# A change to a kernel

A Trainium2 kernel in raw Bass. Each change is traced through the code before it is run; then its result is given, and at the end why.

## The inputs

From the reference program:

~~~python
kernel_name = 'mk_adaln_attn_ffn_d1_seqx_r8_3b5f33'
~~~

The reference program's inputs, by name, type and shape:

~~~text
x: float32 [32, 128, 128]
cond_512: float32 [32, 64]
L0_cond_weight: float32 [128, 128]
L0_cond_bias: float32 [128]
L0_cond_affine_w: float32 [128, 64]
L0_cond_affine_b: float32 [128]
L0_attn_Wq: float32 [128, 1024]
L0_attn_Wk: float32 [128, 256]
L0_attn_Wv: float32 [128, 256]
L0_attn_Wpost: float32 [1024, 128]
L0_cond2_k_aff_w: float32 [128, 64]
L0_cond2_k_aff_b: float32 [128]
L0_cond2_k_w: float32 [128, 128]
L0_cond2_k_b: float32 [128]
L0_cond2_o_aff_w: float32 [128, 64]
L0_cond2_o_aff_b: float32 [128]
L0_cond2_o_w: float32 [128, 128]
L0_cond2_o_b: float32 [128]
L0_ffn_gate_w: float32 [8, 128]
L0_ffn_W1: float32 [8, 128, 128]
L0_ffn_b1: float32 [8, 128]
L0_ffn_W2: float32 [8, 128, 128]
L0_ffn_b2: float32 [8, 128]
~~~

## The kernel

This version passes the check below. Parts that the changes do not touch are left out, as marked.

~~~python
from contextlib import ExitStack
import numpy as np
import concourse.bass as bass
from concourse import mybir
F32 = mybir.dt.float32
BF16 = mybir.dt.bfloat16
I32 = mybir.dt.int32
ALU = mybir.AluOpType
ACT = mybir.ActivationFunctionType
AX = mybir.AxisListType
P = 128
BATCH = 32
TOKENS = BATCH * P
COND = 64
GROUPS, HPG, KEY = 4, 4, 64
HEADS = GROUPS * HPG
CHUNKS = HEADS * KEY // P
MH, MD = 16, 8
SHIFTS = MH // 2 + 1
EXPERTS = 8
CAP = int(1.25 * TOKENS / EXPERTS)
QUAD = 4
QUADS = BATCH // QUAD
CLAMP = 256.0
EPS = 1e-8
KEY_SCALE = 1.0 / KEY ** 0.5
MIX_SCALE = 1.0 / MD ** 0.5
EARLY, RECENT = range(BATCH - QUAD), range(BATCH - QUAD, BATCH)
LOOP_FROM, LOOP_TO = 4, BATCH - 2
def build(nc, xT, condT, aff_wT, aff_b, mod_wT, mod_b, wq, wk, wv, wpost, gate_wT,
          w1, b1T, w2, b2, out):
    ctx = ExitStack()
    with ctx:
        def sb(name, shape, dt=F32):
            return ctx.enter_context(nc.sbuf_tensor(name, shape, dt))
        def pb(name, shape, dt=F32):
            return ctx.enter_context(nc.psum_tensor(name, shape, dt))
        def sem(name):
            return ctx.enter_context(nc.semaphore(name))
        x_all = sb("x_all", [P, TOKENS])
        tok_all = sb("tok_all", [P, TOKENS])
        acc_all = sb("acc_all", [P, BATCH, P])
        logits = sb("logits", [P, BATCH, EXPERTS])
        ident = sb("ident", [P, P])
        ones = sb("ones", [P, P])
        pick = sb("pick", [P, HEADS, P], BF16)
        cond_sb = sb("cond_sb", [COND, BATCH])
        affw_sb = sb("affw_sb", [COND, 3, P])
        affb_sb = sb("affb_sb", [P, 3])
        modw_sb = sb("modw_sb", [P, 3, P])
        modb_sb = sb("modb_sb", [P, 3])
        wq_sb = sb("wq_sb", [P, HEADS * KEY])
# ... lines 53 to 65 left out
        root = sb("root", [P, 3, BATCH])
        inv_root = sb("inv_root", [P, 3, BATCH])
        newton = sb("newton", [P, 3, BATCH])
        xs = sb("xs", [P, 2, P])
        y_raw = sb("y_raw", [P, P])
        yT = sb("yT", [P, P])
        qT = sb("qT", [P, 2, CHUNKS, P])
        q16 = sb("q16", [P, 2, CHUNKS, P], BF16)
        k_pad = sb("k_pad", [P, 2, GROUPS, 2, P])
        k16 = sb("k16", [P, 2, GROUPS, 2, P], BF16)
        v1 = sb("v1", [P, 2, GROUPS, KEY + 1])
        row_max = sb("row_max", [P, P])
        neg_max = sb("neg_max", [P, P], BF16)
        prob = sb("prob", [P, 2, HPG, P])
        recip_den = sb("recip_den", [P, 2, HPG])
        att = sb("att", [P, HEADS, KEY])
        attT = sb("attT", [P, CHUNKS, P])
        x1s = sb("x1s", [P, P])
        kxT = sb("kxT", [P, P])
        kx2 = sb("kx2", [P, 2, 2 * P])
        pair = sb("pair", [P, SHIFTS, P])
        score = sb("score", [P, MH, 2 * MH])
# ... lines 88 to 121 left out
        bank_s = pb("bank_s", [P, HPG, P])
        bank_t = [pb(f"bank_t{i}", [P, HPG, P]) for i in range(2)]
        bank_a = [pb(f"bank_a{i}", [P, 512]) for i in range(2)]
        misc = [pb(f"misc{i}", [P, QUAD, P]) for i in range(3)]
# ... lines 126 to 128 left out
        def att_bank(g):
            return bank_a[g % 2][:, 0:HPG * (KEY + 1)].rearrange("p (w e) -> p w e", e=KEY + 1)
# ... lines 131 to 134 left out
        s_const, s_blank, s_zero = sem("const"), sem("blank"), sem("zero")
        s_style_mm, s_style, s_sq, s_power_mm = sem("style_mm"), sem("style"), sem("sq"), sem("power_mm")
        s_power, s_root, s_demod = sem("power"), sem("root"), sem("demod")
        s_xs, s_y_mm, s_y_raw, s_yT, s_xy = sem("xs"), sem("y_mm"), sem("y_raw"), sem("yT"), sem("xy")
        s_q_mm, s_q, s_kv_mm, s_k, s_v = sem("q_mm"), sem("q"), sem("kv_mm"), sem("k"), sem("v")
        s_q16, s_k16 = sem("q16"), sem("k16")
        s_s_mm, s_max, s_t_mm, s_prob = sem("s_mm"), sem("max"), sem("t_mm"), sem("prob")
        s_av_mm, s_rden, s_att = sem("av_mm"), sem("rden"), sem("att")
        s_neg_mm, s_neg = sem("neg_mm"), sem("neg")
        s_attT_mm, s_attT = sem("attT_mm"), sem("attT")
        s_post_mm, s_x1T, s_x1s, s_kx_mm, s_kxT = sem("post_mm"), sem("x1T"), sem("x1s"), sem("kx_mm"), sem("kxT")
        s_kxn_mm, s_kx2, s_x1n_mm, s_x1n = sem("kxn_mm"), sem("kx2"), sem("x1n_mm"), sem("x1n")
        s_pair, s_score, s_twice, s_mirror = sem("pair"), sem("score"), sem("twice"), sem("mirror")
        s_hmax, s_shifted, s_weight = sem("hmax"), sem("shifted"), sem("weight")
        s_hden, s_hrden, s_lo, s_hi = sem("hden"), sem("hrden"), sem("lo"), sem("hi")
        s_msum, s_mix, s_mixT_mm, s_mixT = sem("msum"), sem("mix"), sem("mixT_mm"), sem("mixT")
# ... lines 151 to 157 left out
        ROUTE_STEPS = {}
        def n(b):
            return b + 1
        def need(eng, s, v):
            if not (isinstance(v, int) and v <= 0):
                eng.wait_ge(s, v)
        def has(b):
            return not isinstance(b, int) or 0 <= b < BATCH
        def bank_users(bank, s):
            a, c, h, d = s + 1, s - 1, s - 2, s - 3
            return ((("q0", a, [(s_q, 2 * a + 1)]), ("q1", a, [(s_q, 2 * a + 2)]),
                     ("kv", a, [(s_v, n(a)), (s_k, 4 * n(a))]), ("y", a + 1, [(s_y_raw, n(a + 1))])),
                    (("att0", c, [(s_attT, 2 * c + 1)]), ("neg", s, [(s_neg, n(s))]), ("kx", c, [(s_kxT, n(c))]),
                     ("kxn", c, [(s_kx2, n(c))]), ("o", d, [(s_tok, n(d))])),
                    (("att1", c, [(s_attT, 2 * c + 2)]), ("post", c, [(s_x1T, n(c))]), ("mix", d, [(s_mixT, n(d))])))[bank]
        def bank_free(eng, bank, s, use):
            now = bank_users(bank, s)
            at = [u[0] for u in now].index(use)
            for _, b, readers in (*reversed(now[:at]), *reversed(bank_users(bank, s - 1))):
                if has(b):
                    for sm, v in readers:
                        eng.wait_ge(sm, v)
                    return
        def slots(eng, slot):
            for s in range(-2, LOOP_FROM):
                slot(s, s % 2)
            with eng.Fori(LOOP_FROM // 2, LOOP_TO // 2) as two:
                slot(two * 2, 0)
                slot(two * 2 + 1, 1)
            for s in range(LOOP_TO, BATCH + 3):
                slot(s, s % 2)
        def s_is(s, number):
            return isinstance(s, int) and s == number
        def late(s):
            return isinstance(s, int) and s > BATCH
        def col(b):
            return bass.ds(b * P, P)
        block = ctx.enter_context(nc.Block())
        @block.vector
        def _(dve):
            V = nc.vector
            V.memset(ones[:, :], 1.0).then_inc(s_zero, 1)
            V.memset(b2_rows[:, :, :], 0.0).then_inc(s_zero, 1)
            V.memset(k_pad[:, :, :, :, :], 0.0).then_inc(s_zero, 1)
            V.memset(v1[:, :, :, :], 1.0).then_inc(s_zero, 1)
            V.memset(row_max[:, :], 0.0).then_inc(s_zero, 1)
            dve.wait_ge(s_ld_modw, 16)
            V.tensor_tensor(modw_sq[:, :, :], modw_sb[:, :, :], modw_sb[:, :, :], ALU.mult).then_inc(s_sq, 1)
            dve.wait_ge(s_style, 3)
            V.tensor_tensor(style_sq[:, :, :], style[:, :, :], style[:, :, :], ALU.mult).then_inc(s_sq, 1)
            dve.wait_ge(s_power_mm, 1)
            V.tensor_scalar(power[:, :, :], misc[1][:, 0, 0:3 * BATCH].rearrange("p (m b) -> p m b", m=3),
# ... lines 210 to 212 left out
            dve.wait_ge(s_demod, 1)
            V.tensor_tensor(newton[:, :, :], inv_root[:, :, :], inv_root[:, :, :], ALU.mult).then_inc(s_demod, 1)
            dve.wait_ge(s_demod, 2)
            V.tensor_tensor(newton[:, :, :], newton[:, :, :], power[:, :, :], ALU.mult).then_inc(s_demod, 1)
            dve.wait_ge(s_demod, 3)
            V.tensor_scalar(newton[:, :, :], newton[:, :, :], -0.5, 1.5, ALU.mult, ALU.add).then_inc(s_demod, 1)
            dve.wait_ge(s_demod, 4)
            V.tensor_tensor(demod[:, :, :], newton[:, :, :], inv_root[:, :, :], ALU.mult).then_inc(s_demod, 1)
            dve.wait_ge(s_zero, 5)
            def group_max(s, g):
                dve.wait_ge(s_s_mm, 4 * s + g + 1)
                need(dve, s_neg_mm, n(s - 1))
                V.tensor_reduce(row_max[:, HPG * g:HPG * (g + 1)], bank_s[:, :, :], AX.X,
                                ALU.max).then_inc(s_max, 1)
            def invert(s, g):
                dve.wait_ge(s_av_mm, 4 * s + g + 1)
                need(dve, s_att, 4 * s + g - 1)
                V.reciprocal(recip_den[:, g % 2, :].unsqueeze(2), att_bank(g)[:, :, KEY:KEY + 1]).then_inc(s_rden, 1)
            def normalise(s, g):
                need(dve, s_attT_mm, 2 * n(s - 1))
                dve.wait_ge(s_rden, 4 * s + g + 1)
                V.tensor_tensor(att[:, HPG * g:HPG * (g + 1), :], att_bank(g)[:, :, 0:KEY],
                                recip_den[:, g % 2, :].unsqueeze(2).to_broadcast([P, HPG, KEY]),
                                ALU.mult).then_inc(s_att, 1)
            steps = [0]
            def step(ins):
                steps[0] += 1
                ins.then_inc(s_rt, 1)
                dve.wait_ge(s_rt, steps[0])
                return steps[0]
            def over_e(t):
                return t.unsqueeze(2).to_broadcast([P, t.shape[1], EXPERTS])
            def over_t(t, tiles=range(BATCH)):
                return t[:, :].unsqueeze(1).to_broadcast([P, len(tiles), EXPERTS])
            def part(t, tiles):
                return t[:, tiles[0]:tiles[-1] + 1]
            def first_choice(tiles):
                lg, rs, cd, fi = (part(t, tiles) for t in (logits, rest, cand, first))
                top, key_ = part(r_max, tiles), part(r_key, tiles)
                step(V.tensor_reduce(top, lg, AX.X, ALU.max))
                ROUTE_STEPS["exp", tiles[0]] = step(V.tensor_tensor(rs, lg, over_e(top), ALU.subtract))
                step(V.scalar_tensor_tensor(out=cd, in0=rs, scalar=0.0, in1=over_t(rank8, tiles),
                                            op0=ALU.is_equal, op1=ALU.mult))
                step(V.tensor_reduce(key_, cd, AX.X, ALU.max))
                step(V.tensor_tensor(fi, over_t(rank8, tiles), over_e(key_), ALU.is_equal))
            def second_choice(tiles, exps):
                rs, cd, fi, ch, gt = (part(t, tiles) for t in (rest, cand, first, chosen, gates))
                top, key_ = part(r_max, tiles), part(r_key, tiles)
                dve.wait_ge(s_rt_exp, exps)
                step(V.scalar_tensor_tensor(out=rs, in0=fi, scalar=-2.0, in1=gt, op0=ALU.mult, op1=ALU.add))
                step(V.tensor_reduce(top, rs, AX.X, ALU.max))
                step(V.tensor_tensor(cd, rs, over_e(top), ALU.is_equal))
                step(V.tensor_tensor(cd, cd, over_t(rank8, tiles), ALU.mult))
                step(V.tensor_reduce(key_, cd, AX.X, ALU.max))
                step(V.tensor_tensor(ch, over_t(rank8, tiles), over_e(key_), ALU.is_equal))
                step(V.tensor_tensor(ch, ch, fi, ALU.add))
            def slot(s, j):
                a, c, h, d = s + 1, s - 1, s - 2, s - 3
                A, B, C, H, D = has(a), has(s), has(c), has(h), has(d)
                ja, jc, jh, jd = 1 - j, 1 - j, j, 1 - j
                if A:
                    dve.wait_ge(s_yT, n(a))
                    V.tensor_tensor(x_all[:, col(a)], x_all[:, col(a)], yT[:, :], ALU.add).then_inc(s_xy, 1)
                if D:
                    dve.wait_ge(s_weight, n(d))
                    need(dve, s_mix, n(d - 1))
                    V.tensor_tensor(mix_lo[:, :, :].rearrange("p r (h e) -> p r h e", e=MD),
                                    weight[:, jd, 0:MH // 2, :].unsqueeze(3).to_broadcast([P, MH // 2, MH, MD]),
                                    bass.AP(kx2, jd * 2 * P, [[4 * P, P], [MD, MH // 2], [MD, MH], [1, MD]]),
                                    ALU.mult).then_inc(s_lo, 1)
                if B:
                    group_max(s, 3)
                if D:
                    V.tensor_reduce(h_den[:, :], weight[:, jd, :, :].rearrange("p r h -> p h r"), AX.X,
                                    ALU.add).then_inc(s_hden, 1)
                    dve.wait_ge(s_lo, 4 * d + 1)
                    V.tensor_tensor(mix_lo[:, 0:4, :], mix_lo[:, 0:4, :], mix_lo[:, 4:8, :], ALU.add).then_inc(s_lo, 1)
                if C:
# ... lines 291 to 300 left out
                def mixed():
                    if D:
                        dve.wait_ge(s_lo, 4 * d + 4)
                        dve.wait_ge(s_hi, 4 * d + 4)
                        V.tensor_tensor(mix_sum[:, :], mix_lo[:, 0, :], mix_hi[:, 0, :], ALU.add).then_inc(s_msum, 1)
                        dve.wait_ge(s_hrden, n(d))
                        dve.wait_ge(s_msum, n(d))
                        need(dve, s_mixT_mm, n(d - 1))
                        V.tensor_tensor(mix[:, :].rearrange("p (h e) -> p h e", e=MD),
                                        mix_sum[:, :].rearrange("p (h e) -> p h e", e=MD),
                                        h_rden[:, :].unsqueeze(2).to_broadcast([P, MH, MD]), ALU.mult).then_inc(s_mix, 1)
                def head_scores():
                    if H:
                        dve.wait_ge(s_pair, n(h))
                        need(dve, s_shifted, n(h - 1))
                        V.tensor_reduce(score[:, 0:SHIFTS, 0:MH], pair[:, :, :].rearrange("p r (h e) -> p r h e", e=MD),
                                        AX.X, ALU.add).then_inc(s_score, 1)
                    if H:
                        dve.wait_ge(s_score, n(h))
                        V.tensor_copy(score[:, 1:MH // 2, MH:2 * MH], score[:, 1:MH // 2, 0:MH]).then_inc(s_twice, 1)
                    if H:
                        dve.wait_ge(s_twice, n(h))
                        top = MH // 2 - 1
                        V.tensor_copy(score[:, SHIFTS:MH, 0:MH],
                                      bass.AP(score, top * (2 * MH - 1) + MH,
                                              [[2 * MH * MH, P], [-(2 * MH - 1), top], [1, MH]])).then_inc(s_mirror, 1)
                    if H:
                        dve.wait_ge(s_mirror, n(h))
                        V.tensor_reduce(h_max[:, :], score[:, :, 0:MH].rearrange("p r h -> p h r"), AX.X,
                                        ALU.max).then_inc(s_hmax, 1)
                    if H:
                        dve.wait_ge(s_hmax, n(h))
                        need(dve, s_weight, n(h - 1))
                        V.tensor_tensor(shifted[:, :, :], score[:, :, 0:MH],
                                        h_max[:, :].unsqueeze(1).to_broadcast([P, MH, MH]),
                                        ALU.subtract).then_inc(s_shifted, 1)
                if s_is(s, BATCH + 2):
                    dve.wait_ge(s_log, 1)
                    dve.wait_ge(s_const, 3)
                    first_choice(EARLY)
                if late(s):
                    head_scores()
                    mixed()
                    if s == BATCH + 2:
                        second_choice(EARLY, 1)
                else:
                    mixed()
                    head_scores()
                if A:
                    dve.wait_ge(s_k, 4 * n(a))
                    need(dve, s_s_mm, 4 * n(a - 2))
                    V.tensor_copy(k16[:, ja, :, :, :], k_pad[:, ja, :, :, :]).then_inc(s_k16, 1)
                if B:
                    invert(s, 0)
                if B:
                    normalise(s, 0)
                if B:
                    invert(s, 1)
# ... lines 359 to 372 left out
                if has(a + 1):
                    dve.wait_ge(s_y_raw, n(a + 1))
                    need(dve, s_kv_mm, n(a))
                    need(dve, s_xy, n(a))
# ... lines 377 to 414 left out
            with dve.Fori(0, runs) as k:
                with dve.Fori(0, QUADS // 2) as two:
                    q = two * 2
                    for i in range(2):
                        dve.wait_ge(s_gate_now, k + 1)
                        dve.wait_ge(s_e_mm, k * QUADS + q + i + 1)
                        for t in range(QUAD):
# ... lines 422 to 424 left out
                            V.scalar_tensor_tensor(out=row, in0=bank_e[i][:, t, :], scalar=gate, in1=row,
                                                   op0=ALU.mult, op1=ALU.add).then_inc(s_e, 1)
        @block.sync
        def _(sp):
            for t, src in ((cond_sb[:, :], condT), (affw_sb[:, :, :], aff_wT), (affb_sb[:, :], aff_b),
                           (modb_sb[:, :], mod_b)):
                sp.dma_start(t, src).then_inc(s_ld_mod, 16)
            sp.dma_start(modw_sb[:, :, :], mod_wT).then_inc(s_ld_modw, 16)
            half = TOKENS // 2
            sp.dma_start(x_all[:, 0:QUAD * P], xT[:, 0:QUAD * P]).then_inc(s_ld_x0, 16)
            sp.dma_start(wk_sb[:, :], wk).then_inc(s_ld_qkv, 16)
            sp.dma_start(wv_sb[:, :], wv).then_inc(s_ld_qkv, 16)
            sp.dma_start(wq_sb[:, :], wq).then_inc(s_ld_qkv, 16)
            sp.dma_start(x_all[:, QUAD * P:half], xT[:, QUAD * P:half]).then_inc(s_ld_x, 16)
            sp.dma_start(x_all[:, half:TOKENS], xT[:, half:TOKENS]).then_inc(s_ld_x, 16)
            sp.dma_start(wpost_sb[:, :, :], wpost.rearrange("(c k) n -> k c n", k=P)).then_inc(s_ld_post, 16)
            sp.dma_start(gate_sb[:, :], gate_wT).then_inc(s_ld_post, 16)
            sp.dma_start(w1_sb[:, :, :], w1.rearrange("e h f -> h e f")).then_inc(s_ld_ffn, 16)
            sp.dma_start(w2_sb[:, :, :], w2.rearrange("e h f -> h e f")).then_inc(s_ld_ffn, 16)
            sp.dma_start(b1_sb[:, :], b1T).then_inc(s_ld_ffn, 16)
            sp.wait_ge(s_zero, 2)
            for i in range(P // EXPERTS):
                sp.dma_start(b2_rows[i * EXPERTS:(i + 1) * EXPERTS, i, :], b2).then_inc(s_ld_ffn, 16)
            sp.wait_ge(s_rt, ROUTE_STEPS["n"])
            before_last = sp.value_load(n_run[0:1, 1:2], min_val=1, max_val=EXPERTS - 1)
            for q in range(QUADS):
                sp.wait_ge(s_e, before_last * (QUADS * QUAD) + (q + 3) * QUAD)
                sp.dma_start(out[q * QUAD * P:(q + 1) * QUAD * P, :].rearrange("(t p) c -> p t c", p=P),
                             acc_all[:, q * QUAD:(q + 1) * QUAD, :]).then_inc(s_out, 16)
            sp.wait_ge(s_out, 16 * QUADS)
        @block.tensor
        def _(pe):
            mm = nc.tensor.matmul
            pe.wait_ge(s_ld_mod, 64)
            for m in range(3):
                last = mm(misc[0][:, 0, m * BATCH:(m + 1) * BATCH], affw_sb[:, m, :], cond_sb[:, :],
                          start=(m == 0), stop=True, skip_group_check=True)
            last.then_inc(s_style_mm, 1)
            pe.wait_ge(s_sq, 2)
            for m in range(3):
                last = mm(misc[1][:, 0, m * BATCH:(m + 1) * BATCH], modw_sq[:, m, :], style_sq[:, m, :],
                          start=(m == 0), stop=True, skip_group_check=True)
            last.then_inc(s_power_mm, 1)
            pe.wait_ge(s_power, 1)
            pe.wait_ge(s_const, 2)
            pe.wait_ge(s_ld_qkv, 48)
            def scores(s, j, g):
                need(pe, s_max, 4 * s + g)
                for i in range(2):
                    last = mm(bank_s[:, 2 * i:2 * i + 2, :], q16[:, j, 2 * g + i, :],
                              k16[:, j, g, :, :], start=(i == 0), stop=True, skip_group_check=True)
                last.then_inc(s_s_mm, 1)
            def scores_t(s, j, g):
                need(pe, s_prob, 4 * s + g - 1)
                for par in range(2):
                    mm(bank_t[g % 2][:, par:HPG:2, :], k_pad[:, j, g, par, :],
                       qT[:, j, 2 * g:2 * g + 2, :], start=(par == 0), stop=False, skip_group_check=True)
                for w in range(HPG):
                    last = mm(bank_t[g % 2][:, w, :], pick[:, HPG * g + w, :], neg_max[:, :],
                              start=False, stop=True, skip_group_check=True)
                last.then_inc(s_t_mm, 1)
            def attend(s, j, g):
                pe.wait_ge(s_prob, 4 * s + g + 1)
                need(pe, s_att, 4 * s + g - 1)
                for w in range(HPG):
                    last = mm(att_bank(g)[:, w, :], prob[:, g % 2, w, :], v1[:, j, g, :],
                              start=(w == 0), stop=True, skip_group_check=True)
                last.then_inc(s_av_mm, 1)
            def queries(b, half):
                for c in range(4 * half, 4 * half + 4):
                    last = mm(misc[0][:, c % 4, :], wq_sb[:, c * P:(c + 1) * P], yT[:, :],
                              start=(c % 4 == 0), stop=True, skip_group_check=True)
                last.then_inc(s_q_mm, 1)
            def att_transpose(b, half):
                pe.wait_ge(s_att, 4 * b + 2 * half + 2)
                for c in range(4 * half, 4 * half + 4):
                    last = nc.tensor.transpose(misc[1 + half][:, c % 4, :],
                                               att[:, 2 * c:2 * c + 2, :].rearrange("p h e -> p (h e)"),
                                               ident[:, :])
                last.then_inc(s_attT_mm, 1)
            half_early = len(EARLY) // 2
            def gate_logits(tiles):
                bank = bank_s if tiles[0] in EARLY else misc[0]
                pe.wait_ge(s_tok, tiles[-1] + 1)
                for b in tiles:
                    last = mm(bank[:, :, :].rearrange("p w f -> p (w f)")[:, b * EXPERTS:(b + 1) * EXPERTS],
                              tok_all[:, col(b)], gate_sb[:, :], start=(b in (EARLY[0], RECENT[0])), stop=True, skip_group_check=True)
                last.then_inc(s_log_mm, 1)
            def x1_transpose(quads):
                pe.wait_ge(s_x1T, BATCH)
                for q in quads:
                    need(pe, s_x1n, q - 3)
                    for t in range(QUAD):
                        last = nc.tensor.transpose(bank_x[q % 4][:, t, :], x_all[:, col(q * QUAD + t)], ident[:, :])
                    last.then_inc(s_x1n_mm, 1)
            def slot(s, j):
                a, c, h, d = s + 1, s - 1, s - 2, s - 3
                A, B, C, H, D = has(a), has(s), has(c), has(h), has(d)
# ... lines 523 to 527 left out
                if C:
                    bank_free(pe, 1, s, "att0")
                    att_transpose(c, 0)
                if C:
                    bank_free(pe, 2, s, "att1")
                    att_transpose(c, 1)
                if A:
                    pe.wait_ge(s_yT, n(a))
                    queries(a, 0)
                if B:
                    scores(s, j, 3)
                if C:
                    if isinstance(s, int) and c == 0:
                        pe.wait_ge(s_ld_post, 32)
                    pe.wait_ge(s_attT, 2 * n(c))
                    for k in range(CHUNKS):
                        last = mm(misc[2][:, 0, :], wpost_sb[:, k, :], attT[:, k, :],
                                  start=(k == 0), stop=(k == CHUNKS - 1))
                    last.then_inc(s_post_mm, 1)
                if B:
                    bank_free(pe, 1, s, "neg")
                    pe.wait_ge(s_max, 4 * s + 4)
                    nc.tensor.transpose(misc[1][:, 0, :], row_max[:, :], ident[:, :]).then_inc(s_neg_mm, 1)
                if A:
                    bank_free(pe, 0, s, "q1")
                    queries(a, 1)
                if B:
                    pe.wait_ge(s_neg, n(s))
                    scores_t(s, j, 0)
                if C:
                    bank_free(pe, 1, s, "kx")
                    pe.wait_ge(s_x1s, n(c))
                    mm(misc[1][:, 0, :], modw_sb[:, 1, :], x1s[:, :], start=True, stop=True).then_inc(s_kx_mm, 1)
                if B:
                    scores_t(s, j, 1)
                if C:
                    pe.wait_ge(s_kxT, n(c))
                    nc.tensor.transpose(misc[1][:, 0, :], kxT[:, :], ident[:, :]).then_inc(s_kxn_mm, 1)
                if D:
                    bank_free(pe, 2, s, "mix")
                    pe.wait_ge(s_mix, n(d))
                    nc.tensor.transpose(misc[2][:, 0, :], mix[:, :], ident[:, :]).then_inc(s_mixT_mm, 1)
                if A:
                    bank_free(pe, 0, s, "kv")
# ... lines 572 to 574 left out
                    mm(misc[0][:, 2:4, :].rearrange("p a f -> p (a f)"), yT[:, :], wv_sb[:, :], start=False,
                       stop=True, skip_group_check=True).then_inc(s_kv_mm, 1)
                if B:
                    attend(s, j, 0)
                if D:
                    bank_free(pe, 1, s, "o")
                    pe.wait_ge(s_mixT, n(d))
                    mm(misc[1][:, 0, :], modw_sb[:, 2, :], mixT[:, :], start=True, stop=True).then_inc(s_o_mm, 1)
                if B:
                    scores_t(s, j, 2)
                if B:
                    attend(s, j, 1)
                if A:
                    pe.wait_ge(s_q16, n(a))
                    pe.wait_ge(s_k16, n(a))
                    scores(a, ja, 0)
                if B:
# ... lines 592 to 598 left out
                if has(a + 1):
                    bank_free(pe, 0, s, "y")
                    pe.wait_ge(s_xs, n(a + 1))
                    mm(misc[0][:, 0, :], modw_sb[:, 0, :], xs[:, j, :], start=True, stop=True).then_inc(s_y_mm, 1)
                if A:
# ... lines 604 to 623 left out
            for q in range(QUADS):
                need(pe, s_b2, q - len(bank_b) + 1)
                i = q * QUAD
                mm(bank_b[q % len(bank_b)], gatesT[:, i // 16, :],
                   b2_rows[:, i % 16:i % 16 + QUAD, :],
                   start=True, stop=True).then_inc(s_b2_mm, 1)
            def hidden(q, i):
                mm(bank_t[i][:, :, :], w1_now[:, :], tok_all[:, bass.ds(q * QUAD * P, QUAD * P)],
                   start=True, stop=True).then_inc(s_h_mm, 1)
            def output(k, q, i):
                pe.wait_ge(s_w2_now, k + 1)
                pe.wait_ge(s_h, k * QUADS + q + 1)
                pe.wait_ge(s_e, (k * QUADS + q + 1) * QUAD)
                for t in range(QUAD):
                    last = mm(bank_e[i][:, t, :], hT[:, i, t * P:(t + 1) * P],
                              w2_run[:, bass.ds(k, 1), :].rearrange("p a f -> p (a f)"),
                              start=(t == 0), stop=True, skip_group_check=True)
                last.then_inc(s_e_mm, 1)
            pe.wait_ge(s_tok, BATCH)
            pe.wait_ge(s_rt, ROUTE_STEPS["n"])
# ... lines 644 to 658 left out
        def _(act):
            def f(out_, in_, func=ACT.Copy, **kw):
                return nc.scalar.activation(out_, in_, func, **kw)
# ... lines 662 to 664 left out
            for m in range(3):
                f(style[:, m, :], misc[0][:, 0, m * BATCH:(m + 1) * BATCH], ACT.Identity,
                  bias=affb_sb[:, m:m + 1], scale=gains[m]).then_inc(s_style, 1)
            act.wait_ge(s_power, 1)
            f(root[:, :, :], power[:, :, :], ACT.Sqrt).then_inc(s_root, 1)
            act.wait_ge(s_demod, 5)
            act.wait_ge(s_zero, 5)
            def exp_scores(s, g):
                act.wait_ge(s_t_mm, 4 * s + g + 1)
                need(act, s_av_mm, 4 * s + g - 1)
                f(prob[:, g % 2, :, :], bank_t[g % 2][:, :, :], ACT.Exp, scale=KEY_SCALE).then_inc(s_prob, 1)
            def copy_q(b, j, half):
                act.wait_ge(s_q_mm, 2 * b + half + 1)
                need(act, s_t_mm, 4 * n(b - 2))
                need(act, s_q16, n(b - 2))
                f(qT[:, j, 4 * half:4 * half + 4, :], misc[0][:, :, :]).then_inc(s_q, 1)
            def copy_att(b, half):
                need(act, s_post_mm, n(b - 1))
                act.wait_ge(s_attT_mm, 2 * b + half + 1)
                f(attT[:, 4 * half:4 * half + 4, :], misc[1 + half][:, :, :]).then_inc(s_attT, 1)
            def route_exp(tiles):
                act.wait_ge(s_rt, ROUTE_STEPS["exp", tiles[0]])
                f(gates[:, tiles[0]:tiles[-1] + 1, :], rest[:, tiles[0]:tiles[-1] + 1, :], ACT.Exp).then_inc(s_rt_exp, 1)
            def copy_logits(tiles, products):
                act.wait_ge(s_log_mm, products)
                bank = bank_s if tiles[0] in EARLY else misc[0]
                cols = slice(tiles[0] * EXPERTS, (tiles[-1] + 1) * EXPERTS)
                f(logits[:, tiles[0]:tiles[-1] + 1, :].rearrange("p t e -> p (t e)"),
                  bank[:, :, :].rearrange("p w f -> p (w f)")[:, cols]).then_inc(s_log, 1)
            def copy_x1(quads):
                for q in quads:
                    act.wait_ge(s_x1n_mm, q + 1)
                    f(acc_all[:, q * QUAD:(q + 1) * QUAD, :], bank_x[q % 4]).then_inc(s_x1n, 1)
            def slot(s, j):
                a, c, h, d = s + 1, s - 1, s - 2, s - 3
                A, B, C, H, D = has(a), has(s), has(c), has(h), has(d)
                ja, jc, jh, jd = 1 - j, 1 - j, j, 1 - j
                def head_weights():
                    if H:
                        act.wait_ge(s_shifted, n(h))
                        need(act, s_mix, n(h - 2))
                        need(act, s_hi, 4 * n(h - 2))
                        f(weight[:, jh, :, :], shifted[:, :, :], ACT.Exp, scale=MIX_SCALE).then_inc(s_weight, 1)
                if s_is(s, BATCH + 2):
                    copy_logits(EARLY, 2)
# ... lines 710 to 713 left out
                    copy_att(c, 0)
                    copy_att(c, 1)
                if A:
                    copy_q(a, ja, 0)
                if B:
                    act.wait_ge(s_neg_mm, n(s))
                    need(act, s_t_mm, 4 * n(s - 1))
                    f(neg_max[:, :], misc[1][:, 0, :], scale=-1.0).then_inc(s_neg, 1)
                if C:
                    act.wait_ge(s_x1T, n(c))
                    need(act, s_kx_mm, n(c - 1))
                    act.wait_ge(s_demod, 5)
                    f(x1s[:, :], x_all[:, col(c)], scale=style[:, 1, bass.ds(c, 1)]).then_inc(s_x1s, 1)
                if A:
                    copy_q(a, ja, 1)
                if B:
                    exp_scores(s, 0)
                if C:
                    act.wait_ge(s_kx_mm, n(c))
                    need(act, s_kxn_mm, n(c - 1))
                    act.wait_ge(s_demod, 5)
                    f(kxT[:, :], misc[1][:, 0, :], ACT.Identity, scale=demod[:, 1, bass.ds(c, 1)],
                      bias=modb_sb[:, 1:2]).then_inc(s_kxT, 1)
                if B:
                    exp_scores(s, 1)
                if C:
# ... lines 740 to 742 left out
                    f(kx2[:, jc, :].rearrange("p (r f) -> p r f", r=2),
                      misc[1][:, 0:1, :].to_broadcast([P, 2, P])).then_inc(s_kx2, 1)
                if D:
                    act.wait_ge(s_mixT_mm, n(d))
                    need(act, s_o_mm, n(d - 1))
                    act.wait_ge(s_style, 3)
                    f(mixT[:, :], misc[2][:, 0, :], scale=style[:, 2, bass.ds(d, 1)]).then_inc(s_mixT, 1)
                if A:
                    act.wait_ge(s_kv_mm, n(a))
                    need(act, s_t_mm, 4 * n(a - 2))
                    need(act, s_k16, n(a - 2))
                    for src in range(2):
                        for par in range(2):
                            f(k_pad[par * KEY:(par + 1) * KEY, ja, src:GROUPS:2, par, :],
                              misc[0][src * KEY:(src + 1) * KEY, 0:2, :]).then_inc(s_k, 1)
                if A:
                    act.wait_ge(s_q, 2 * n(a))
                    need(act, s_s_mm, 4 * n(a - 2))
                    f(q16[:, ja, :, :], qT[:, ja, :, :]).then_inc(s_q16, 1)
                if not late(s):
                    head_weights()
                if A:
                    need(act, s_av_mm, 4 * n(a - 2))
                    f(v1[:, ja, :, 0:KEY],
                      misc[0][:, 2:4, :].rearrange("p a (g e) -> p (a g) e", e=KEY)).then_inc(s_v, 1)
                if B:
                    exp_scores(s, 2)
# ... lines 770 to 776 left out
                if has(a + 1):
# ... lines 778 to 780 left out
                    f(y_raw[:, :], misc[0][:, 0, :], ACT.Identity, scale=demod[:, 0, bass.ds(a + 1, 1)],
                      bias=modb_sb[:, 0:1]).then_inc(s_y_raw, 1)
                if s_is(s, BATCH + 2):
                    copy_logits(RECENT, 4)
# ... lines 785 to 789 left out
            def set_expert(k, e):
                f(gate_run[:, bass.ds(k, 1), :].rearrange("p a t -> p (a t)"),
                  gates[:, :, bass.ds(e, 1)].rearrange("p t a -> p (t a)")).then_inc(s_gate_now, 1)
                f(w2_run[:, bass.ds(k, 1), :], w2_sb[:, bass.ds(e, 1), :]).then_inc(s_w2_now, 1)
            def set_hidden(e):
                f(b1_now[:, :], b1_sb[:, bass.ds(e, 1)]).then_inc(s_b1, 1)
                f(w1_now[:, :], w1_sb[:, bass.ds(e, 1), :].rearrange("p a f -> p (a f)")).then_inc(s_w1, 1)
            def relu(count, i):
                act.wait_ge(s_h_mm, count)
                f(hT[:, i, :], bank_t[i][:, :, :].rearrange("p t f -> p (t f)"), ACT.Relu,
                  bias=b1_now[:, :]).then_inc(s_h, 1)
# ... lines 801 to 819 left out
                for i in range(2):
                    relu(k * QUADS + (QUADS + 1 + i), i)
        @block.gpsimd
        def _(pool):
            G = nc.gpsimd
            G.memset(ident[:, :], 0.0).then_inc(s_blank, 1)
            G.memset(pick[:, :, :], 0.0).then_inc(s_blank, 1)
            pool.wait_ge(s_blank, 2)
            G.affine_select(out=ident[:, :], in_=ident[:, :], compare_op=ALU.not_equal, fill=1.0, base=0,
                            pattern=[[-1, P]], channel_multiplier=1).then_inc(s_const, 1)
            G.affine_select(out=pick[:, :, :], in_=pick[:, :, :], compare_op=ALU.not_equal, fill=1.0, base=0,
                            pattern=[[-1, HEADS], [0, P]], channel_multiplier=1).then_inc(s_const, 1)
            pool.wait_ge(s_style, 3)
            def slot(s, j):
                a, c, h, d = s + 1, s - 1, s - 2, s - 3
                A, B, C, H, D = has(a), has(s), has(c), has(h), has(d)
                ja, jc, jh, jd = 1 - j, 1 - j, j, 1 - j
                def xs_of(b, jb):
                    need(pool, s_y_mm, n(b - 2))
                    pool.wait_ge(s_style, 3)
                    G.tensor_tensor(xs[:, jb, :], x_all[:, col(b)],
                                    style[:, 0, bass.ds(b, 1)].to_broadcast([P, P]), ALU.mult).then_inc(s_xs, 1)
                if D:
                    pool.wait_ge(s_weight, n(d))
                    need(pool, s_msum, n(d - 1))
                    G.tensor_tensor(mix_hi[:, :, :].rearrange("p r (h e) -> p r h e", e=MD),
                                    weight[:, jd, MH // 2:MH, :].unsqueeze(3).to_broadcast([P, MH // 2, MH, MD]),
                                    bass.AP(kx2, jd * 2 * P + MD * MH // 2,
                                            [[4 * P, P], [MD, MH // 2], [MD, MH], [1, MD]]),
                                    ALU.mult).then_inc(s_hi, 1)
                    for i, r in enumerate((4, 2, 1)):
                        pool.wait_ge(s_hi, 4 * d + i + 1)
                        G.tensor_tensor(mix_hi[:, 0:r, :], mix_hi[:, 0:r, :], mix_hi[:, r:2 * r, :],
                                        ALU.add).then_inc(s_hi, 1)
                if C:
                    pool.wait_ge(s_kx2, n(c))
                    need(pool, s_score, n(c - 1))
                    G.tensor_tensor(pair[:, :, :],
                                    bass.AP(kx2, jc * 2 * P, [[4 * P, P], [0, SHIFTS], [1, P]]),
                                    bass.AP(kx2, jc * 2 * P, [[4 * P, P], [MD, SHIFTS], [1, P]]),
                                    ALU.mult).then_inc(s_pair, 1)
                if isinstance(s, int) and s == -2:
                    pool.wait_ge(s_ld_x0, 16)
                if isinstance(s, int) and s + 2 == QUAD:
                    pool.wait_ge(s_ld_x, 32)
                if has(s + 2):
                    xs_of(s + 2, j)
                if isinstance(s, int) and s == 0:
                    for e in range(EXPERTS):
                        G.memset(index8[:, e:e + 1], float(e))
                        last = G.memset(rank8[:, e:e + 1], float(EXPERTS - e))
                    last.then_inc(s_const, 1)
            slots(pool, slot)
_INS = ("xT", "condT", "aff_wT", "aff_b", "mod_wT", "mod_b", "wq", "wk", "wv", "wpost", "gate_wT",
        "w1", "b1T", "w2", "b2")
def kernel(x, cond_512, L0_cond_weight, L0_cond_bias, L0_cond_affine_w, L0_cond_affine_b, L0_attn_Wq,
           L0_attn_Wk, L0_attn_Wv, L0_attn_Wpost, L0_cond2_k_aff_w, L0_cond2_k_aff_b, L0_cond2_k_w,
           L0_cond2_k_b, L0_cond2_o_aff_w, L0_cond2_o_aff_b, L0_cond2_o_w, L0_cond2_o_b, L0_ffn_gate_w,
           L0_ffn_W1, L0_ffn_b1, L0_ffn_W2, L0_ffn_b2):
# ... lines 879 to 893 left out
    ins = [nc.dram_tensor(f"in_{k}", arrays[k].shape, mybir.dt.from_np(arrays[k].dtype),
                          kind="ExternalInput").ap() for k in _INS]
    out = nc.dram_tensor("out", (TOKENS, P), F32, kind="ExternalOutput").ap()
# ... lines 897 to 900 left out
~~~

## The check

Each version is built for the chip and then run in the instruction-level simulator with its race detector on. The run must end, and the outputs must be finite and agree with the reference within bounds. A version can fail by a data race, a semaphore race, a deadlock, NaN or inf, wrong values, a read of memory that it has not written, or a refusal by the build. The simulator fills memory that was never written with NaN and refuses most reads of bytes that still belong to an earlier tile.

## Change 1, to the kernel above

~~~diff
--- before.py
+++ after.py
@@ -43,7 +43,7 @@
         logits = sb("logits", [P, BATCH, EXPERTS])
         ident = sb("ident", [P, P])
         ones = sb("ones", [P, P])
-        pick = sb("pick", [P, HEADS, P], BF16)
+        own_head = sb("own_head", [P, HEADS])
         cond_sb = sb("cond_sb", [COND, BATCH])
         affw_sb = sb("affw_sb", [COND, 3, P])
         affb_sb = sb("affb_sb", [P, 3])
@@ -69,13 +69,13 @@
         xs = sb("xs", [P, 2, P])
         y_raw = sb("y_raw", [P, P])
         yT = sb("yT", [P, P])
-        qT = sb("qT", [P, 2, CHUNKS, P])
-        q16 = sb("q16", [P, 2, CHUNKS, P], BF16)
-        k_pad = sb("k_pad", [P, 2, GROUPS, 2, P])
-        k16 = sb("k16", [P, 2, GROUPS, 2, P], BF16)
+        qT = sb("qT", [P, 2, HEADS, P])
+        q16 = sb("q16", [P, 2, HEADS, P], BF16)
+        k_one = sb("k_one", [P, 2, GROUPS, P])
+        k16 = sb("k16", [P, 2, GROUPS, P], BF16)
         v1 = sb("v1", [P, 2, GROUPS, KEY + 1])
         row_max = sb("row_max", [P, P])
-        neg_max = sb("neg_max", [P, P], BF16)
+        neg_max = sb("neg_max", [P, P])
         prob = sb("prob", [P, 2, HPG, P])
         recip_den = sb("recip_den", [P, 2, HPG])
         att = sb("att", [P, HEADS, KEY])
@@ -141,6 +141,7 @@
         s_s_mm, s_max, s_t_mm, s_prob = sem("s_mm"), sem("max"), sem("t_mm"), sem("prob")
         s_av_mm, s_rden, s_att = sem("av_mm"), sem("rden"), sem("att")
         s_neg_mm, s_neg = sem("neg_mm"), sem("neg")
+        s_own = sem("own")
         s_attT_mm, s_attT = sem("attT_mm"), sem("attT")
         s_post_mm, s_x1T, s_x1s, s_kx_mm, s_kxT = sem("post_mm"), sem("x1T"), sem("x1s"), sem("kx_mm"), sem("kxT")
         s_kxn_mm, s_kx2, s_x1n_mm, s_x1n = sem("kxn_mm"), sem("kx2"), sem("x1n_mm"), sem("x1n")
@@ -165,8 +166,8 @@
             return not isinstance(b, int) or 0 <= b < BATCH
         def bank_users(bank, s):
             a, c, h, d = s + 1, s - 1, s - 2, s - 3
-            return ((("q0", a, [(s_q, 2 * a + 1)]), ("q1", a, [(s_q, 2 * a + 2)]),
-                     ("kv", a, [(s_v, n(a)), (s_k, 4 * n(a))]), ("y", a + 1, [(s_y_raw, n(a + 1))])),
+            return ((("q0", a, [(s_q, 4 * a + 2)]), ("q1", a, [(s_q, 4 * a + 4)]),
+                     ("kv", a, [(s_v, n(a)), (s_k, 2 * n(a))]), ("y", a + 1, [(s_y_raw, n(a + 1))])),
                     (("att0", c, [(s_attT, 2 * c + 1)]), ("neg", s, [(s_neg, n(s))]), ("kx", c, [(s_kxT, n(c))]),
                      ("kxn", c, [(s_kx2, n(c))]), ("o", d, [(s_tok, n(d))])),
                     (("att1", c, [(s_attT, 2 * c + 2)]), ("post", c, [(s_x1T, n(c))]), ("mix", d, [(s_mixT, n(d))])))[bank]
@@ -198,7 +199,12 @@
             V = nc.vector
             V.memset(ones[:, :], 1.0).then_inc(s_zero, 1)
             V.memset(b2_rows[:, :, :], 0.0).then_inc(s_zero, 1)
-            V.memset(k_pad[:, :, :, :, :], 0.0).then_inc(s_zero, 1)
+            V.memset(k_one[KEY:P, :, :, :], 0.0).then_inc(s_zero, 1)
+            V.memset(k16[KEY:P, :, :, :], 0.0).then_inc(s_zero, 1)
+            V.memset(qT[KEY:P, :, :, :], 0.0).then_inc(s_zero, 1)
+            V.memset(q16[KEY:P, :, :, :], 0.0).then_inc(s_zero, 1)
+            dve.wait_ge(s_zero, 3)
+            V.memset(k_one[KEY:KEY + HEADS, :, :, :], 1.0).then_inc(s_zero, 1)
             V.memset(v1[:, :, :, :], 1.0).then_inc(s_zero, 1)
             V.memset(row_max[:, :], 0.0).then_inc(s_zero, 1)
             dve.wait_ge(s_ld_modw, 16)
@@ -218,11 +224,11 @@
             V.tensor_scalar(newton[:, :, :], newton[:, :, :], -0.5, 1.5, ALU.mult, ALU.add).then_inc(s_demod, 1)
             dve.wait_ge(s_demod, 4)
             V.tensor_tensor(demod[:, :, :], newton[:, :, :], inv_root[:, :, :], ALU.mult).then_inc(s_demod, 1)
-            dve.wait_ge(s_zero, 5)
+            dve.wait_ge(s_zero, 9)
             def group_max(s, g):
                 dve.wait_ge(s_s_mm, 4 * s + g + 1)
                 need(dve, s_neg_mm, n(s - 1))
-                V.tensor_reduce(row_max[:, HPG * g:HPG * (g + 1)], bank_s[:, :, :], AX.X,
+                V.tensor_reduce(row_max[:, KEY + HPG * g:KEY + HPG * (g + 1)], bank_s[:, :, :], AX.X,
                                 ALU.max).then_inc(s_max, 1)
             def invert(s, g):
                 dve.wait_ge(s_av_mm, 4 * s + g + 1)
@@ -273,6 +279,8 @@
                 if A:
                     dve.wait_ge(s_yT, n(a))
                     V.tensor_tensor(x_all[:, col(a)], x_all[:, col(a)], yT[:, :], ALU.add).then_inc(s_xy, 1)
+                if B:
+                    group_max(s, 3)
                 if D:
                     dve.wait_ge(s_weight, n(d))
                     need(dve, s_mix, n(d - 1))
@@ -280,8 +288,6 @@
                                     weight[:, jd, 0:MH // 2, :].unsqueeze(3).to_broadcast([P, MH // 2, MH, MD]),
                                     bass.AP(kx2, jd * 2 * P, [[4 * P, P], [MD, MH // 2], [MD, MH], [1, MD]]),
                                     ALU.mult).then_inc(s_lo, 1)
-                if B:
-                    group_max(s, 3)
                 if D:
                     V.tensor_reduce(h_den[:, :], weight[:, jd, :, :].rearrange("p r h -> p h r"), AX.X,
                                     ALU.add).then_inc(s_hden, 1)
@@ -347,9 +353,9 @@
                     mixed()
                     head_scores()
                 if A:
-                    dve.wait_ge(s_k, 4 * n(a))
+                    dve.wait_ge(s_k, 2 * n(a))
                     need(dve, s_s_mm, 4 * n(a - 2))
-                    V.tensor_copy(k16[:, ja, :, :, :], k_pad[:, ja, :, :, :]).then_inc(s_k16, 1)
+                    V.tensor_copy(k16[0:KEY, ja, :, :], k_one[0:KEY, ja, :, :]).then_inc(s_k16, 1)
                 if B:
                     invert(s, 0)
                 if B:
@@ -466,23 +472,19 @@
                           start=(m == 0), stop=True, skip_group_check=True)
             last.then_inc(s_power_mm, 1)
             pe.wait_ge(s_power, 1)
-            pe.wait_ge(s_const, 2)
+            pe.wait_ge(s_const, 1)
             pe.wait_ge(s_ld_qkv, 48)
             def scores(s, j, g):
                 need(pe, s_max, 4 * s + g)
-                for i in range(2):
-                    last = mm(bank_s[:, 2 * i:2 * i + 2, :], q16[:, j, 2 * g + i, :],
-                              k16[:, j, g, :, :], start=(i == 0), stop=True, skip_group_check=True)
+                for w in range(HPG):
+                    last = mm(bank_s[:, w, :], q16[:, j, HPG * g + w, :], k16[:, j, g, :],
+                              start=(w == 0), stop=True, skip_group_check=True)
                 last.then_inc(s_s_mm, 1)
             def scores_t(s, j, g):
                 need(pe, s_prob, 4 * s + g - 1)
-                for par in range(2):
-                    mm(bank_t[g % 2][:, par:HPG:2, :], k_pad[:, j, g, par, :],
-                       qT[:, j, 2 * g:2 * g + 2, :], start=(par == 0), stop=False, skip_group_check=True)
-                for w in range(HPG):
-                    last = mm(bank_t[g % 2][:, w, :], pick[:, HPG * g + w, :], neg_max[:, :],
-                              start=False, stop=True, skip_group_check=True)
-                last.then_inc(s_t_mm, 1)
+                pe.wait_ge(s_own, 4 * s + g + 1)
+                mm(bank_t[g % 2][:, :, :], k_one[:, j, g, :], qT[:, j, HPG * g:HPG * (g + 1), :],
+                   start=True, stop=True).then_inc(s_t_mm, 1)
             def attend(s, j, g):
                 pe.wait_ge(s_prob, 4 * s + g + 1)
                 need(pe, s_att, 4 * s + g - 1)
@@ -531,11 +533,15 @@
                 if C:
                     bank_free(pe, 2, s, "att1")
                     att_transpose(c, 1)
+                if B:
+                    scores(s, j, 3)
                 if A:
                     pe.wait_ge(s_yT, n(a))
                     queries(a, 0)
                 if B:
-                    scores(s, j, 3)
+                    bank_free(pe, 1, s, "neg")
+                    pe.wait_ge(s_max, 4 * s + 4)
+                    nc.tensor.transpose(misc[1][:, 0, :], row_max[:, :], ident[:, :]).then_inc(s_neg_mm, 1)
                 if C:
                     if isinstance(s, int) and c == 0:
                         pe.wait_ge(s_ld_post, 32)
@@ -545,15 +551,10 @@
                                   start=(k == 0), stop=(k == CHUNKS - 1))
                     last.then_inc(s_post_mm, 1)
                 if B:
-                    bank_free(pe, 1, s, "neg")
-                    pe.wait_ge(s_max, 4 * s + 4)
-                    nc.tensor.transpose(misc[1][:, 0, :], row_max[:, :], ident[:, :]).then_inc(s_neg_mm, 1)
+                    scores_t(s, j, 0)
                 if A:
                     bank_free(pe, 0, s, "q1")
                     queries(a, 1)
-                if B:
-                    pe.wait_ge(s_neg, n(s))
-                    scores_t(s, j, 0)
                 if C:
                     bank_free(pe, 1, s, "kx")
                     pe.wait_ge(s_x1s, n(c))
@@ -668,7 +669,7 @@
             act.wait_ge(s_power, 1)
             f(root[:, :, :], power[:, :, :], ACT.Sqrt).then_inc(s_root, 1)
             act.wait_ge(s_demod, 5)
-            act.wait_ge(s_zero, 5)
+            act.wait_ge(s_zero, 9)
             def exp_scores(s, g):
                 act.wait_ge(s_t_mm, 4 * s + g + 1)
                 need(act, s_av_mm, 4 * s + g - 1)
@@ -677,7 +678,9 @@
                 act.wait_ge(s_q_mm, 2 * b + half + 1)
                 need(act, s_t_mm, 4 * n(b - 2))
                 need(act, s_q16, n(b - 2))
-                f(qT[:, j, 4 * half:4 * half + 4, :], misc[0][:, :, :]).then_inc(s_q, 1)
+                for par in range(2):
+                    f(qT[0:KEY, j, HEADS // 2 * half + par:HEADS // 2 * (half + 1):2, :],
+                      misc[0][par * KEY:(par + 1) * KEY, :, :]).then_inc(s_q, 1)
             def copy_att(b, half):
                 need(act, s_post_mm, n(b - 1))
                 act.wait_ge(s_attT_mm, 2 * b + half + 1)
@@ -717,17 +720,17 @@
                     copy_q(a, ja, 0)
                 if B:
                     act.wait_ge(s_neg_mm, n(s))
-                    need(act, s_t_mm, 4 * n(s - 1))
-                    f(neg_max[:, :], misc[1][:, 0, :], scale=-1.0).then_inc(s_neg, 1)
+                    need(act, s_own, 4 * n(s - 1))
+                    f(neg_max[KEY:KEY + HEADS, :], misc[1][KEY:KEY + HEADS, 0, :], scale=-1.0).then_inc(s_neg, 1)
                 if C:
                     act.wait_ge(s_x1T, n(c))
                     need(act, s_kx_mm, n(c - 1))
                     act.wait_ge(s_demod, 5)
                     f(x1s[:, :], x_all[:, col(c)], scale=style[:, 1, bass.ds(c, 1)]).then_inc(s_x1s, 1)
+                if B:
+                    exp_scores(s, 0)
                 if A:
                     copy_q(a, ja, 1)
-                if B:
-                    exp_scores(s, 0)
                 if C:
                     act.wait_ge(s_kx_mm, n(c))
                     need(act, s_kxn_mm, n(c - 1))
@@ -752,13 +755,12 @@
                     need(act, s_t_mm, 4 * n(a - 2))
                     need(act, s_k16, n(a - 2))
                     for src in range(2):
-                        for par in range(2):
-                            f(k_pad[par * KEY:(par + 1) * KEY, ja, src:GROUPS:2, par, :],
-                              misc[0][src * KEY:(src + 1) * KEY, 0:2, :]).then_inc(s_k, 1)
-                if A:
-                    act.wait_ge(s_q, 2 * n(a))
+                        f(k_one[0:KEY, ja, src:GROUPS:2, :],
+                          misc[0][src * KEY:(src + 1) * KEY, 0:2, :]).then_inc(s_k, 1)
+                if A:
+                    act.wait_ge(s_q, 4 * n(a))
                     need(act, s_s_mm, 4 * n(a - 2))
-                    f(q16[:, ja, :, :], qT[:, ja, :, :]).then_inc(s_q16, 1)
+                    f(q16[0:KEY, ja, :, :], qT[0:KEY, ja, :, :]).then_inc(s_q16, 1)
                 if not late(s):
                     head_weights()
                 if A:
@@ -823,12 +825,12 @@
         def _(pool):
             G = nc.gpsimd
             G.memset(ident[:, :], 0.0).then_inc(s_blank, 1)
-            G.memset(pick[:, :, :], 0.0).then_inc(s_blank, 1)
+            G.memset(own_head[:, :], 0.0).then_inc(s_blank, 1)
             pool.wait_ge(s_blank, 2)
             G.affine_select(out=ident[:, :], in_=ident[:, :], compare_op=ALU.not_equal, fill=1.0, base=0,
                             pattern=[[-1, P]], channel_multiplier=1).then_inc(s_const, 1)
-            G.affine_select(out=pick[:, :, :], in_=pick[:, :, :], compare_op=ALU.not_equal, fill=1.0, base=0,
-                            pattern=[[-1, HEADS], [0, P]], channel_multiplier=1).then_inc(s_const, 1)
+            G.affine_select(out=own_head[:, :], in_=own_head[:, :], compare_op=ALU.not_equal, fill=1.0, base=-KEY,
+                            pattern=[[-1, HEADS]], channel_multiplier=1).then_inc(s_const, 1)
             pool.wait_ge(s_style, 3)
             def slot(s, j):
                 a, c, h, d = s + 1, s - 1, s - 2, s - 3
@@ -839,6 +841,21 @@
                     pool.wait_ge(s_style, 3)
                     G.tensor_tensor(xs[:, jb, :], x_all[:, col(b)],
                                     style[:, 0, bass.ds(b, 1)].to_broadcast([P, P]), ALU.mult).then_inc(s_xs, 1)
+                if B:
+                    pool.wait_ge(s_neg, n(s))
+                    pool.wait_ge(s_const, 2)
+                    rows = slice(KEY, KEY + HEADS)
+                    if has(s + 1):
+                        pool.wait_ge(s_xs, n(s + 1))
+                    for g in range(GROUPS):
+                        need(pool, s_own, 4 * s + g)
+                        need(pool, s_t_mm, 4 * n(s - 2))
+                        heads = slice(HPG * g, HPG * (g + 1))
+                        G.tensor_tensor(qT[rows, j, heads, :],
+                                        neg_max[rows, :].unsqueeze(1).to_broadcast([HEADS, HPG, P]),
+                                        own_head[rows, heads].unsqueeze(2).to_broadcast([HEADS, HPG, P]),
+                                        ALU.mult).then_inc(s_own, 1)
+                    pool.wait_ge(s_own, 4 * s + 4)
                 if D:
                     pool.wait_ge(s_weight, n(d))
                     need(pool, s_msum, n(d - 1))
@@ -869,6 +886,7 @@
                         G.memset(index8[:, e:e + 1], float(e))
                         last = G.memset(rank8[:, e:e + 1], float(EXPERTS - e))
                     last.then_inc(s_const, 1)
+                    pool.wait_ge(s_const, 3)
             slots(pool, slot)
 _INS = ("xT", "condT", "aff_wT", "aff_b", "mod_wT", "mod_b", "wq", "wk", "wv", "wpost", "gate_wT",
         "w1", "b1T", "w2", "b2")
~~~

### Trace

1. Hunks in order.
- `pick` becomes `own_head` [128,16] fp32.
- `qT`, `q16` grow to [128,2,16,128]; `k_pad` becomes `k_one` [128,2,4,128]; `k16` shrinks; `neg_max` becomes fp32.
- New semaphore `s_own`.
- `bank_users`: `s_q` 4 per tile, `s_k` 2 per tile.
- DVE prologue: memsets of rows 64:128 of `k_one`, `k16`, `qT`, `q16`, ones in `k_one[64:80]`; `s_zero` total 9.
- `group_max` writes `row_max` columns 64..79; `group_max(s,3)` moves up.
- `k16` copy covers rows 0:64.
- PE: `s_const` wait 1; `scores` four matmuls; `scores_t` one matmul gated by `s_own`; slot reordered.
- ACT: `copy_q` two copies; `neg_max[64:80]`; `exp_scores(s,0)` before `copy_q(a,ja,1)`; `k_one`, `q16` copies.
- Pool: `own_head` select; four products into `qT[64:80]`; `s_const` wait 3.

2. `s_zero` counts. Increments: ones 1, b2_rows 2, k_one 3, k16 4, qT 5, q16 6, k_one ones 7, v1 8, row_max 9. The waits for 9 match the total. `dve.wait_ge(s_zero, 3)` orders the zeros in `k_one[64:128]` before the ones in `k_one[64:80]`; all increments come from the one DVE queue, which the Trainium skill's page "PSUM — Partial Sum Buffer" calls strict FIFO. SP's wait for 2 still names b2_rows.

3. First writers. `k16` and `q16` rows 64:128: memsets, read by PE after `s_q16`/`s_k16`, which follow ACT's and DVE's `s_zero` 9. `qT` rows 80:128 stay zero; rows 64:80 are written by Pool after `s_neg`, which ACT raises after `s_zero` 9. `neg_max[64:80]` is written by ACT before Pool reads exactly those rows. `own_head`: memset, `s_blank` 2, select, then `pool.wait_ge(s_const, 2)`. No unwritten byte is read.

4. Values. `queries` chunk c holds head 2c in rows 0:64 and 2c+1 in rows 64:128. Half 1, par 1 writes heads 9,11,13,15 from chunks 4..7, rows 64:128: correct. `k_one[.., src::2]`: src 1 gives groups 1,3 from `misc[0][64:128, 0:2]`, the old source mapping. Old `scores` put head 4g+2i+par in column 2i+par; new puts head 4g+w in column w, the same order. The select fills where p−64−h=0, so `own_head[64+h,h]=1`. The transpose moves `row_max` column 64+h to row 64+h. Then `scores_t` gives k·q + Σ_r 1·(−max_r·[r=h]) = k·q − max_h, which matches the old `pick` term.

5. Operand legality. `scores_t`: fp32 stationary [128,128], moving 4×128 = 512 columns into one 2 KiB bank, `start=True`. Pool's operands all start at partition 64, 16 rows, in SBUF. ACT reads PSUM from partition 64 or 0 and writes SBUF at 0 or 64, quadrant starts. Space per partition: qT +8192, q16 +4096, k_one −4096, k16 −2048, pick −4096+64, neg_max +256: +2368 bytes; the total cannot be formed from the printed lines.

6. `s_const`. Both prologue increments come from Pool: ident 1, own_head 2, rank8 3. Can PE's wait for 1 be met by the own_head increment? Each core serves its own partitions of consecutive Pool instructions in order and an instruction completes when all eight are done, so ident's increment comes first. In slot 0 Pool's wait for 2 precedes the third increment in its own stream.

7. Bank 0 (`misc[0]`). `queries(a,0)` has no printed `bank_free`, only `s_yT` n(a); lines 523–527 and 377 onward are left out. q1 waits `s_q` 4a+2: a=0 gives 2, a=31 gives 126, both half-0 copies. kv waits 4a+4. y waits `s_v` n(a), `s_k` 2n(a). Counts agree with two increments per half and two per k copy.

8. Bank 1: neg still follows att0 and waits `s_attT` 2c+1; kx waits `s_neg` n(s). Order unchanged.

9. Bank 2 (`misc[2]`). att1 transposes, ACT copies (`s_attT` 2c+2), post waits `s_attT` 2n(c) itself. Moving neg ahead of post drops nothing that post needs.

10. `bank_s`. `scores(s,3)` keeps `s_max` 4s+3 and now precedes `queries(a,0)`. `q16[j]` for tile s was waited on at `scores(a,ja,0)` in the previous slot. `row_max` rewrite waits `s_neg_mm` n(s−1); `group_max(a,0..2)` in the left-out lines use s=a and wait n(a−1), this slot's transpose.

11. `qT` rows 0:64. `scores_t(s)` reads them. The removed `pe.wait_ge(s_neg, n(s))` is replaced by `s_own`. Writer order: `copy_q` → `s_q` 4n(a) → `q16` copy → PE waits `s_q16`. Rewrite waits `s_t_mm` 4n(b−2). `k_one` rows 0:64: `s_k` → DVE `k16` copy → PE waits `s_k16`; rewrite waits `s_t_mm` 4n(a−2) and `s_k16`. Both directions hold.

12. `qT` rows 64:80. Slot 0: Pool raises `s_own` 1..4; PE waits 1,2,3,4. Slot 10: 41..44. Slot 31: 125..128. Same-parity rewrite waits `s_t_mm` 4n(s−2): slot 2 needs 4, slot 10 needs 36. ACT's accesses to `qT` touch rows 0:64 only, so they are disjoint from Pool's. `neg_max` rewrite waits `s_own` 4n(s−1): slot 1 needs 4, all reads of slot 0. In the loop s is symbolic, from 4 to 29, and all values are positive.

13. Deadlock? Slot s chain: PE `scores(s,3)` → DVE `group_max(s,3)` (after `s_yT` n(a) and the add) → PE neg → ACT `neg_max` → Pool products → PE `scores_t(s,0)`. ACT before `neg_max`: `copy_att` needs att transposes, `copy_q(a,0)` needs `queries(a,0)`; PE issues both before neg. PE post needs `copy_att`. ACT next: `x1s` needs `s_x1T` after post, issued before `scores_t(s,0)`. `exp_scores(s,0)` needs `scores_t(s,0)`; `copy_q(a,1)` needs `queries(a,1)`, right after it, waiting only on `s_q` 4a+2.

14. Does Pool's new top-of-slot stall close a cycle? Pool waits `s_neg` n(s) before `mix_hi(d)`, `pair(c)`, `xs(s+2)`. The neg path needs none of them: `s_yT` n(a) comes from `xs(a)`, written in Pool's slot s−1. DVE's `mixed()` needs `s_hi`, which Pool gives after the products and `s_weight` n(d) from ACT's slot s−1. The producer of `s_x1T` lies in left-out lines (291–300), printed position before `mixed()`. `pair(c)` needs `s_kx2` n(c), reachable after `scores_t(s,1)`, and `s_score` n(c−1) = n(h), from `head_scores` in this slot, needing `pair(h)` from slot s−1. `pool.wait_ge(s_xs, n(s+1))` names Pool's own earlier write: slot 0 needs 2, given in slots −2 and −1. In slot 31 `has(32)` is false and it is skipped. No cycle appears.

15. ACT's reorder. `exp_scores(s,0)` reads `bank_t[0]` after `s_t_mm` 4s+1; `scores_t(s,2)` waits `s_prob` 4s+1 before rewriting it. `copy_q(a,1)` reads `misc[0]` until `s_q` 4a+4, which kv awaits.

16. Weighing. No printed line shows a fault: counts, first writes and values agree. The riskiest new access is Pool's write to `qT[64:80, j]` between matmul reads; `need(pool, s_t_mm, 4 * n(s - 2))` closes it on one side and `pe.wait_ge(s_own, 4 * s + g + 1)` on the other. Residual risk lies in left-out waits and the SBUF total. The version is expected to pass.

Verdict before the run: it passes the check (chance of passing: 72 in 100).

### Result

The version failed with a data race.

~~~text
RaceCondition: Serialization hazard (Pool instruction with Q7 core 4 reading SBUF partitions 64-79 then Pool instruction with Q7 core 0 reading SBUF partitions 64-79): the earlier instruction is Pool instruction #323 and engine Pool is only synchronized with Pool instructions through #322 when the current instruction issues; two Q7 cores both reading, or both writing, the same 16 SBUF partitions at the same time can corrupt data and hang the Pool engine (seen on trn2 hardware). Make the Pool engine wait for the earlier instruction's completion before it issues the current one.
Earlier instruction:
I-3449 :  PL TensorTensor wait:S[score]>=29 out=[dt.float32@pair_set:[[1152, 128], [1, 1152]]] in=[dt.float32@kx2_set+256:[[512, 128], [0, 9], [1, 128]], dt.float32@kx2_set+256:[[512, 128], [8, 9], [1, 128]]] op=AluOpType.mult  update:S[pair]++1
Current instruction:
I-3454 :  PL TensorTensor wait:S[t_mm]>=120 out=[dt.float32@qT_set+264192:[[4096, 16], [1, 512]]] in=[dt.float32@neg_max_set+8192:[[128, 16], [0, 4], [1, 128]], dt.float32@own_head_set+1024:[[16, 16], [1, 4], [0, 128]]] op=AluOpType.mult  update:S[own]++1
~~~

## Trying a fix

The message pairs two Pool instructions on partitions 64-79. The earlier one, #323, waits `s_score` 29 = n(c-1), so it is `pair(29)` of slot 30; it starts at partition 0 and core 4 serves 64-79. The current one waits `s_t_mm` 120 = 4n(s-2), so it is the first product of slot 31; its operands start at partition 64 and core 0 serves 64-79. Elsewhere `pool.wait_ge(s_xs, n(s + 1))` names the `xs` write that follows `pair` in slot s-1. Slot 30 issues no `xs`, because 32 is outside BATCH, and in slot 31 the guard `if has(s + 1):` skips the wait. That guard is the fault. Slot 31 must wait for `s_pair` n(h) = 30 before its first product. An `else` there covers the only uncovered case; later products already wait `s_own`.

~~~diff
--- before.py
+++ after.py
@@ -848,4 +848,6 @@
                     if has(s + 1):
                         pool.wait_ge(s_xs, n(s + 1))
+                    else:
+                        pool.wait_ge(s_pair, n(h))
                     for g in range(GROUPS):
                         need(pool, s_own, 4 * s + g)
~~~

`pair(29)` raises `s_pair` to 30, and the new wait asks for exactly 30 in slot 31, so all cores have finished it before a core changes partitions. The wait names an instruction already issued in the same queue, so it adds no cycle; no count or byte of space changes. The wait for `s_own` 128 still guards `mix_hi` afterwards. What remains is a second fault behind the first, perhaps in the tail or in left-out lines, which is less likely than a pass. Chance of passing: 88 in 100.

The patched version passed the check.

The run confirms that the wait closes the race, and the check found no second fault; the patched version was not run on a chip. It cures the fault, giving up only the overlap of the `pair` product's tail with slot 31's first product. "Slot 31 must wait" is too narrow: a wait for the same count after `pair` in slot 30 would serve too.

## Why change 1 failed

The rule is the message's: two Pool instructions in which different Q7 cores both read, or both write, the same 16 SBUF partitions need a completion wait between them. The Trainium skill's page "GPSIMD Engine Reference" agrees that consecutive Pool instructions are no barrier. Before the change `pair` had only 128-partition neighbours, with one core mapping. The message reports corruption and hangs seen on trn2 hardware; this version was not run on a chip.

The trace in hindsight. Step 14 stood on the spot: "In slot 31 `has(32)` is false and it is skipped. No cycle appears." It tested the `s_xs` wait only for deadlock and never asked what a wait on "Pool's own earlier write" was for. The printed code showed a pattern: `s_xs` before the 16-row products, `s_own` between and after them, `s_const` 3 after slot 0's memsets. Each fences the products from a Pool neighbour. Listing Pool's last instruction per slot would have shown the one slot without a fence.

Step 5 passed the operands ("all start at partition 64, 16 rows") without asking which core serves them, and step 12 checked only shared bytes. Step 6 took a fixed core mapping, which serves for its two 128-partition selects. It is false as a general rule: the cores are counted from the operand's start partition, so it holds only for operands that start at partition 0. Step 16's "No printed line shows a fault" is false, and so is its placing of the residual risk in left-out waits and the SBUF total: both racing instructions and the skipped wait are printed. The counts in steps 2, 5, 7 and 12 hold on recount.

To carry over. When a change leaves Pool instructions near each other whose operands start at different partitions, name the Pool instructions before and after each in every slot. Where different cores read, or write, the same 16 partitions in two of them, find the completion wait between the two. Check the edge slots above all, where `has(...)` removes both the usual neighbour and its wait.
